# A change to a kernel

A Trainium2 kernel in raw Bass. Each change is traced through the code before it is run; then its result is given, and at the end why.

## The inputs

The reference program's inputs, by name, type and shape:

~~~text
x: float32 [8, 512, 256]
ctx_512: float32 [8, 1024, 128]
L0_attn_conv_w: float32 [256, 1, 3, 3]
L0_attn_pe_w: float32 [256, 256]
L0_attn_qkv_w: float32 [768, 256]
L0_attn_out_w: float32 [256, 256]
L0_xattn_Wk: float32 [256, 256]
L0_xattn_bk: float32 [256]
L0_xattn_Wq: float32 [256, 256]
L0_xattn_bq: float32 [256]
L0_xattn_Wv: float32 [256, 256]
L0_xattn_bv: float32 [256]
L0_xattn_Wck: float32 [128, 256]
L0_xattn_bck: float32 [256]
L0_xattn_Wcq: float32 [256, 256]
L0_xattn_bcq: float32 [256]
L0_xattn_Wcv: float32 [128, 256]
L0_xattn_bcv: float32 [256]
L0_xattn_Wp: float32 [256, 256]
L0_xattn_bp: float32 [256]
L0_ffn_signatures_raw: float32 [64, 256]
L0_ffn_knot_values: float32 [8]
L0_ffn_temperature: float32 [1]
L0_ffn_compress_w1: float32 [256, 64]
L0_ffn_compress_b1: float32 [64]
L0_ffn_compress_w2: float32 [64, 2]
L0_ffn_compress_b2: float32 [2]
L0_ffn_spline_w1: float32 [64, 2, 16]
L0_ffn_spline_b1: float32 [64, 16]
L0_ffn_spline_w2: float32 [64, 16, 1]
L0_ffn_spline_b2: float32 [64, 1]
L0_ffn_directions: float32 [64, 256]
L0_ffn_norm_gamma: float32 [256]
L0_ffn_norm_beta: float32 [256]
L0_ffn_output_scale: float32 [1]
~~~

## The kernel

This version passes the check below. Parts that the changes do not touch are left out, as marked.

~~~python
import concourse.bass as bass
from concourse import mybir
from contextlib import ExitStack
class Steps:
    def __init__(self, sem, per_batch, b):
        self.sem, self.per_batch, self.b, self.n = sem, per_batch, b, 0
    def mark(self, instruction):
        instruction.then_inc(self.sem, 1)
        self.n += 1
    def wait(self, engine):
        engine.wait_ge(self.sem, self.b * self.per_batch + self.n)
    def end(self):
        assert self.n == self.per_batch, (self.n, self.per_batch)
def decoder_layer(nc, x, xT, ctxT, conv_w, peT, qkvT, outT, Wk, bk, Wq, bq, Wv, bv, Wck, bck, Wcq, bcq,
                  Wcv, bcv, Wp, bp, signatures, knots, temperature, cw1, cb1, cw2, cb2, sw1, sb1, sw2, sb2,
                  directions, gamma, beta, output_scale, out):
    fp32 = mybir.dt.float32
    bf16 = mybir.dt.bfloat16
    ALU = mybir.AluOpType
    ACT = mybir.ActivationFunctionType
    AX = mybir.AxisListType
    B, S, D = x.shape
    CC, SC = ctxT.shape[1:]
    H, HD, P = 16, 16, 128
    KD = D // P
    NT = S // P
    NC = SC // P
    RH = S // H
    TILES = signatures.shape[0]
    CL, TPC = 8, TILES // 8
    NK = knots.shape[0]
    HID = cw1.shape[1]
    G = sw1.shape[2]
    SCALE = 1.0 / HD ** 0.5
    SHIFT = 6 * HD
    ROWS = SHIFT + 3
    RUNS = [(0, 3, 0, 0), (3, 2, 1, 0), (5, 1, 2, 0)]
    MASKED = -1.0e30
    EPS = 1e-5
    ST = CL + TILES
    T_W1 = D
    T_B1 = T_W1 + 2 * G
    T_W2 = T_B1 + G
    T_B2 = T_W2 + G
    TABLE = T_B2 + 1
    SELF, CROSS = 0, 1
    GROUP = 32
    ROUNDS = [[(CROSS, 0, 0), (CROSS, 1, 1), (CROSS, 2, 2), (SELF, 0, 3)],
              [(CROSS, 3, 0), (CROSS, 4, 1), (CROSS, 5, 2), (SELF, 1, 3)],
              [(CROSS, 6, 0), (CROSS, 7, 1), (SELF, 2, 3), (SELF, 3, 3)]]
    SCORES = [(CROSS, 0), (CROSS, 1), (CROSS, 2), (CROSS, 3), (CROSS, 4), (SELF, 3), (SELF, 2), (SELF, 1), (SELF, 0),
              (CROSS, 5), (CROSS, 6), (CROSS, 7)]
    FIRST_SCORES = [(SELF, j) for j in range(4)] + [(CROSS, j) for j in range(8)]
    SELF_MAXIMA = 9
    GROUP_TILES = [[(k, t) for r in ROUNDS for k, t, g in r if g == group] for group in range(4)]
    UNITS = 10
    PART_BUFS = 4
    FIRST = 1
    PV_FIRST = 5
    DVE_STEPS = 100
    SIG_STEPS = 20
    POOL_STEPS = 4
    ctx = ExitStack()
    with ctx:
        def sb(name, shape, dt=fp32):
            return ctx.enter_context(nc.sbuf_tensor(name, shape, dt))
        def sem(name):
            return ctx.enter_context(nc.semaphore(name))
# ... lines 69 to 72 left out
        wq_sb, wk_sb, wv_sb = sb("wq_sb", [P, KD, D]), sb("wk_sb", [P, KD, D]), sb("wv_sb", [P, KD, D])
        wcq_sb, wck_sb, wcv_sb = sb("wcq_sb", [P, KD, D]), sb("wck_sb", [P, D]), sb("wcv_sb", [P, D])
        wp_sb = sb("wp_sb", [P, KD, D])
        bq_col, bk_col = sb("bq_col", [P, KD]), sb("bk_col", [P, KD])
        bcq_col, bck_col = sb("bcq_col", [P, KD]), sb("bck_col", [P, KD])
# ... lines 78 to 97 left out
        featB = sb("featB", [P, KD, S])
        x_res = sb("x_res", [P, NT, D])
# ... lines 100 to 106 left out
        q_self, k_self = sb("q_self", [P, H, S], bf16), sb("k_self", [P, H, S], bf16)
        q_cross, k_cross = sb("q_cross", [P, H, S], bf16), sb("k_cross", [P, H, SC], bf16)
# ... lines 109 to 115 left out
        work = sb("work", [P, 6144])
# ... lines 117 to 130 left out
        parts = work[:, 0:3072].bitcast(bf16).rearrange("p (a s n) -> p a s n", a=PART_BUFS, s=3)
# ... lines 132 to 134 left out
        N = NT * ST
        def piece(i, n, t=NT):
            return work[:, 512 * i:512 * i + n].rearrange("p (t n) -> p t n", t=t)
# ... lines 138 to 150 left out
        bank = ctx.enter_context(nc.psum_tensor("bank", [P, 8, 512], fp32))
        def bankb(i, n=1):
            return bank[:, i:i + n, :].rearrange("p a n -> p (a n)").bitcast(bf16)
        waited = {e: sem(f"waited_{n}") for n, e in (("pe", nc.tensor), ("dve", nc.vector), ("pool", nc.gpsimd), ("sp", nc.sync))}
        w_in, x_in, xn_in, ctx_in = sem("w_in"), sem("x_in"), sem("xn_in"), sem("ctx_in")
        const_ready, init_step = sem("const_ready"), sem("init_step")
# ... lines 157 to 162 left out
        n1_step, p1_ready, p1_tr, p1_evac = sem("n1_step"), sem("p1_ready"), sem("p1_tr"), sem("p1_evac")
        o1_mm, o1_evac = sem("o1_mm"), sem("o1_evac")
        feat_tr, feat_evac = sem("feat_tr"), sem("feat_evac")
        out_mm, res_done = sem("out_mm"), sem("res_done")
        ln_stats, ln_rstd, ln_done = sem("ln_stats"), sem("ln_rstd"), sem("ln_done")
        pj_mm, pj_hi, pj_rest, pj_mid, pj_parts = (sem(n) for n in ("pj_mm", "pj_hi", "pj_rest", "pj_mid", "pj_parts"))
        stack_in = [sem("stack_in_self"), sem("stack_in_cross")]
        qk1_out = [sem(f"qk1_out{i}") for i in range(4)]
        parts_out = [sem(f"parts_out{i}") for i in range(PART_BUFS)]
        vj_mm, vj_evac = sem("vj_mm"), sem("vj_evac")
        s_mm, max_done = sem("s_mm"), sem("max_done")
        cross_max, q1_ready = sem("cross_max"), sem("q1_ready")
        parts_ready = [sem("parts_self"), sem("parts_cross")]
        max_tr = [sem("max_tr_self"), sem("max_tr_cross")]
        max_rows, m_step = sem("max_rows"), sem("m_step")
        sT_mm, pT_ready = sem("sT_mm"), sem("pT_ready")
# ... lines 179 to 183 left out
        out_dma = sem("out_dma")
        def own_wait(engine):
            engine.sem_inc(waited[engine], 1)
        def wide(w):
            return w.rearrange("(k p) n -> p k n", p=P)
# ... lines 189 to 197 left out
                   (cb1_col[:], cb1.rearrange("(p o) -> p o", o=1)), (cw2_sb[:], cw2),
                   (cb2_row[:], cb2.partition_broadcast(P)), (table[:, 0:D], directions),
                   (table[:, T_W1:T_B1], sw1.rearrange("t i g -> t (i g)")), (table[:, T_B1:T_W2], sb1),
                   (table[:, T_W2:T_B2], sw2.rearrange("t g o -> t (g o)")), (table[:, T_B2:TABLE], sb2)]
        W_IN = 16 * len(weights)
        unit_list = [(k_cross, 0, 0), (k_cross, 1, 0), (k_cross, 0, S), (k_cross, 1, S),
                     (q_self, 0, 0), (q_self, 1, 0), (k_self, 0, 0), (k_self, 1, 0), (q_cross, 0, 0), (q_cross, 1, 0)]
        unit_bias = [bck_col, bck_col, bck_col, bck_col, bq_col, bq_col, bk_col, bk_col, bcq_col, bcq_col]
        CTX_UNITS = 4
        SELF_UNITS = range(4, 8)
        STACK_IN = (16 * len(RUNS) * len(SELF_UNITS), 16 * len(RUNS) * (UNITS - len(SELF_UNITS)))
        PAIRS, CTX_PAIRS = (NT + NC) // 2, NC // 2
        HT = H // KD
        def parts_stored(b, u):
            per_batch = len(range(u % PART_BUFS, UNITS, PART_BUFS))
            return (b * per_batch + u // PART_BUFS + 1) * 16
        qk_dram = nc.dram_tensor("qk_dram", (2 * KD, P, S), bf16, kind="Internal").ap()
        parts_dram = nc.dram_tensor("parts_dram", (UNITS, 3, P, S), bf16, kind="Internal").ap()
        block = ctx.enter_context(nc.Block())
        @block.sync
        def _(sp):
            for primed in (qk1_in, out_dma):
                sp.sem_inc(primed, FIRST)
            for dst, src in weights:
                sp.dma_start(dst, src).then_inc(w_in, 16)
            def load_x(b):
                sp.wait_ge(conv_done, FIRST + b * KD)
                for k in range(KD):
                    sp.dma_start(xT_pad[:, k, 1:S + 1], xT[b, k * P:(k + 1) * P, :]).then_inc(x_in, 16)
            def chunks(b):
                sp.wait_ge(sT_mm, FIRST + b * H * 8)
                own_wait(nc.sync)
                sp.wait_ge(s_mm, FIRST + b * H * 12)
                own_wait(nc.sync)
                for i in range(2 * KD):
                    sp.wait_ge(qk_evac, b * 2 * KD + i + 1)
                    sp.dma_start(qk_dram[i], qk_nat[:, i, :]).then_inc(qk1_out[i], 16)
                for i in range(2 * KD):
                    sp.wait_ge(qk1_out[i], b * 16 + 16)
                    dst = (q1_chunks if i < KD else k1T)[0:HD, 8 * (i % KD):8 * (i % KD) + 8, :]
                    sp.dma_start(dst, qk_dram[i].rearrange("(c j) s -> j c s", j=HD)).then_inc(qk1_in, 16)
            def batch(b, last=False):
                sp.wait_ge(vj_mm, FIRST + b * PAIRS)
                own_wait(nc.sync)
                sp.wait_ge(pj_mm, FIRST + b * UNITS)
                own_wait(nc.sync)
                sp.dma_start(ctx_sb[:], ctxT[b]).then_inc(ctx_in, 16)
                sp.wait_ge(ln_done, FIRST + b * 4)
                sp.dma_start(x_res[:], x[b].rearrange("(t p) d -> p t d", p=P)).then_inc(xn_in, 16)
                if not last:
                    load_x(b + 1)
                sp.wait_ge(s1_mm, (b + 1) * H * NT)
                own_wait(nc.sync)
                for u in range(UNITS + 1):
                    if u < UNITS:
                        sp.wait_ge(pj_parts, b * UNITS + u + 1)
                        sp.dma_start(parts_dram[u].rearrange("s p n -> p s n"), parts[:, u % PART_BUFS]).then_inc(parts_out[u % PART_BUFS], 16)
                    if u > 0:
                        stack, m, c0 = unit_list[u - 1]
                        sp.wait_ge(parts_out[(u - 1) % PART_BUFS], parts_stored(b, u - 1))
                        for group, n, q_part, k_part in RUNS:
                            dst = stack[HD * group:HD * (group + n), HT * m:HT * (m + 1), c0:c0 + S]
                            if stack is q_self or stack is q_cross:
                                dst = dst.rearrange("p h n -> p (h n)")
                                src = parts_dram[u - 1, q_part].rearrange("(j h) n -> j (h n)", h=HT).unsqueeze(0).broadcast_to([n, HD, HT * S])
                            else:
                                src = parts_dram[u - 1, k_part:k_part + n].rearrange("s (j h) n -> (s j) h n", h=HT)
                            sp.dma_start(dst, src).then_inc(stack_in[SELF if u - 1 in SELF_UNITS else CROSS], 16)
                if not last:
                    chunks(b + 1)
                sp.wait_ge(ln_done, FIRST + 4 * (b + 1))
                sp.dma_start(out[b].rearrange("(t p) d -> p t d", p=P), y_sb[:]).then_inc(out_dma, 16)
            sp.wait_ge(const_ready, 1)
            load_x(0)
            chunks(0)
            with sp.Fori(0, B - 1) as b:
                batch(b)
            batch(B - 1, last=True)
            sp.wait_ge(out_dma, FIRST + 16 * B)
        @block.gpsimd
        def _(pool):
# ... lines 279 to 281 left out
            def init(ins):
                ins.then_inc(init_step, 1)
                n[0] += 1
                pool.wait_ge(init_step, n[0])
# ... lines 286 to 312 left out
            def first_values(b):
                pool.wait_ge(v_evac, b * 2 + 2)
                own_wait(nc.gpsimd)
                for q in range(4):
                    for a in range(4):
                        src = v_nat[RH * q:RH * (q + 1), :, :].rearrange("p g (t a j) -> p g t a j", t=4, a=4)[:, :, :, a, :]
                        dst = v1[RH * a:RH * (a + 1), :, :, :].rearrange("p (g q) t j -> p g q t j", q=4)[:, :, q]
                        nc.gpsimd.tensor_copy(dst, src).then_inc(v1_ready, 1)
                pool.wait_ge(v1_ready, (b + 1) * 16)
                own_wait(nc.gpsimd)
            def batch(b, last=False):
                def rstd(k):
                    pool.wait_ge(ln_stats, b * 16 + 4 * k + 4)
                    own_wait(nc.gpsimd)
                    nc.gpsimd.tensor_scalar(ln_var[:], mv[:, :, 1], EPS, None, ALU.add).then_inc(pool_step, 1)
                    pool.wait_ge(pool_step, b * POOL_STEPS + k + 1)
                    nc.gpsimd.tensor_tensor(ln_r[:], ln_var[:], minus_half[:], ALU.pow).then_inc(ln_rstd, 1)
# ... lines 330 to 375 left out
        def _(act):
# ... lines 377 to 380 left out
            def first_qk(b, *tiles):
                for i in tiles:
                    act.wait_ge(qk_mm, b * 2 * KD + i + 1)
                    if i == 0:
                        act.wait_ge(qk1_in, FIRST + b * 16 * 2 * KD)
                    nc.scalar.copy(qk_nat[:, i, :], bank[:, 6 + i % 2, :]).then_inc(qk_evac, 1)
            def first_v(b):
                for i in range(2):
                    act.wait_ge(v_mm, b * 2 + i + 1)
                    nc.scalar.copy(v_nat[:, 2 * i:2 * i + 2, :].rearrange("p a n -> p (a n)"), bank[:, 4 + i, :]).then_inc(v_evac, 1)
            def first_queries(b):
                act.wait_ge(qk1_in, FIRST + (b + 1) * 16 * 2 * KD)
                for q in range(4):
                    nc.scalar.copy(q1T[0:HD, S * 4 * q:S * 4 * (q + 1)].rearrange("p (s c) -> p c s", c=16),
                                   q1_chunks[:, :, P * q:P * (q + 1)]).then_inc(q1_ready, 1)
            def batch(b, last=False):
                def exp1(h, p):
                    u = b * H + h
                    act.wait_ge(s1_neg, u + 1)
                    if not (isinstance(h, int) and h == 0):
                        act.wait_ge(p1_tr, FIRST + u - 1)
                    for t in range(NT):
                        nc.scalar.activation(e1[:, p, t, :], s1[:, p, t, :], ACT.Exp, bias=neg1[:, p, t:t + 1],
                                             scale=SCALE, accum_out=den1[:, p, t:t + 1]).then_inc(e1_ready, 1)
                def evac1(h):
                    u = b * H + h
                    act.wait_ge(p1_tr, FIRST + u + 1)
                    act.wait_ge(o1_mm, FIRST + u)
                    for i in range(2):
                        nc.scalar.copy(p1T[:, 2 * i:2 * i + 2, :].rearrange("p a n -> p (a n)"), bankb(4 + i)).then_inc(p1_evac, 1)
# ... lines 411 to 418 left out
                evac1(H - 1)
                def features(k, dst, src):
                    act.wait_ge(feat_tr, b * 4 + k + 1)
                    nc.scalar.copy(dst[:].rearrange("p k n -> p (k n)"), src).then_inc(feat_evac, 1)
                def high(u):
                    m = unit_list[u][1]
                    act.wait_ge(pj_mm, FIRST + b * UNITS + u + 1)
                    if u == 0:
                        act.wait_ge(pv_mm, PV_FIRST + b * 4 * H)
                    elif u >= PART_BUFS:
                        act.wait_ge(parts_out[u % PART_BUFS], parts_stored(b, u - PART_BUFS))
                    nc.scalar.activation(parts[:, u % PART_BUFS, 0, :], bank[:, 4 + u % 4, :], ACT.Identity,
                                         bias=unit_bias[u][:, m:m + 1], scale=1.0).then_inc(pj_hi, 1)
                def middle(u):
                    act.wait_ge(pj_rest, b * UNITS + u + 1)
                    nc.scalar.copy(parts[:, u % PART_BUFS, 1, :], rest[:, u % 3, :]).then_inc(pj_mid, 1)
                features(0, featA, bankb(3))
                high(0)
                for u in range(1, UNITS):
                    if u == CTX_UNITS:
                        middle(u - 1)
                        features(1, featB, bank[:, 0:2, :].rearrange("p a n -> p (a n)"))
                        high(u)
                    else:
                        high(u)
                        middle(u - 1)
                middle(UNITS - 1)
                def probabilities(kind, h, p):
                    n = b * H + h
                    for u in range(4):
                        act.wait_ge(sT_mm, FIRST + n * 8 + 4 * kind + u + 1)
                        c = 2 + 2 * (u % 2)
                        if kind == SELF:
                            nc.scalar.activation(pT_self[p][:, u, P * u:S], bank[:, c, 0:S - P * u], ACT.Exp,
                                                 scale=SCALE).then_inc(pT_ready, 1)
                        else:
                            nc.scalar.activation(pT_cross[:, 2 * u:2 * u + 2, :], bank[:, c:c + 2, :], ACT.Exp,
                                                 scale=SCALE).then_inc(pT_ready, 1)
                def groups(h):
                    act.wait_ge(pv_mm, PV_FIRST + (b * H + h) * 4 + 4)
                    nc.scalar.copy(o_groups, bank[:, 6, :]).then_inc(pv_evac, 1)
                def head(h, p):
                    probabilities(SELF, h, p)
                    groups(h - 1)
                    probabilities(CROSS, h, p)
                probabilities(SELF, 0, 0)
                probabilities(CROSS, 0, 0)
                with act.Fori(0, H // 2 - 1) as i:
                    for n in range(2):
                        head(i * 2 + (n + 1), (n + 1) % 2)
                head(H - 1, 1)
                groups(H - 1)
# ... lines 471 to 474 left out
                features(3, featB, bank[:, 2:4, :].rearrange("p a n -> p (a n)"))
                act.wait_ge(route_mm, b + 1)
                nc.scalar.activation(gate_in.rearrange("p (t n) -> p t n", t=NT), bank[:, 0, 0:N].rearrange("p (t n) -> p t n", t=NT),
                                     ACT.Exp, scale=temp[:, 2:3]).then_inc(gate_exp, 1)
                act.wait_ge(gelu_in, b + 1)
                nc.scalar.activation(hT, bank[0:HID, 1, :], ACT.Gelu, bias=cb1_col[:, 0:1], scale=1.0).then_inc(gelu_done, 1)
                if not last:
                    first_qk(b + 1, 2, 3)
                    first_queries(b + 1)
                act.wait_ge(comp_b, b + 1)
                nc.scalar.activation(comp, comp_in, ACT.Tanh).then_inc(comp_done, 1)
                act.wait_ge(expert_tr, b + 1)
                nc.scalar.copy(expertT, bank[0:TILES, 3, :]).then_inc(expert_evac, 1)
            first_qk(0, 0, 1, 2, 3)
# ... lines 489 to 494 left out
        def _(dve):
# ... lines 496 to 501 left out
            def link(ins):
                ins.then_inc(sig_ready, 1)
                setup[0] += 1
                dve.wait_ge(sig_ready, setup[0])
# ... lines 506 to 510 left out
            SIG_NAT = setup[0]
# ... lines 512 to 525 left out
            def convolve(b):
                dve.wait_ge(x_in, b * 16 * KD + 16 * KD)
                for k in range(KD):
                    nc.vector.tensor_scalar(xs[:, k, :], xT_pad[:, k, 0:S], conv_sb[:, k, 0:1], None, ALU.mult).then_inc(conv_step, 1)
                    dve.wait_ge(conv_step, (b * KD + k) * 2 + 1)
                    nc.vector.scalar_tensor_tensor(xs[:, k, :], xT_pad[:, k, 1:S + 1], conv_sb[:, k, 1:2],
                                                   xs[:, k, :], ALU.mult, ALU.add).then_inc(conv_step, 1)
                    dve.wait_ge(conv_step, (b * KD + k) * 2 + 2)
                    nc.vector.scalar_tensor_tensor(xs[:, k, :], xT_pad[:, k, 2:S + 2], conv_sb[:, k, 2:3],
                                                   xs[:, k, :], ALU.mult, ALU.add).then_inc(conv_done, 1)
            def add_position(b):
                dve.wait_ge(pe_mm, b * KD + KD)
                for k in range(KD):
                    nc.vector.tensor_tensor(xs[:, k, :], bank[:, 4 + k, :], xs[:, k, :], ALU.add).then_inc(xs_ready, 1)
            def batch(b, last=False):
                st = Steps(dve_step, DVE_STEPS, b)
                def do(ins):
                    st.mark(ins)
                    st.wait(dve)
                def layernorm(k, src, dst):
                    for t in range(NT):
                        st.mark(nc.vector.bn_stats(stats[:, t, :], src[:, t, :]))
                    st.wait(dve)
                    own_wait(nc.vector)
                    for t in range(NT):
                        nc.vector.bn_aggr(mv[:, t, :], stats[:, t, :]).then_inc(ln_stats, 1)
                    dve.wait_ge(ln_stats, b * 16 + 4 * k + 4)
                    dve.wait_ge(ln_rstd, b * 4 + k + 1)
                    for t in range(NT):
                        ins = nc.vector.tensor_scalar(dst[:, t, :], src[:, t, :], mv[:, t, 0:1], ln_r[:, t:t + 1],
                                                      ALU.subtract, ALU.mult)
                        if t < NT - 1:
                            st.mark(ins)
                        else:
                            ins.then_inc(ln_done, 1)
                    st.wait(dve)
                    dve.wait_ge(ln_done, FIRST + b * 4 + k + 1)
                def scores1(h, p):
                    u = b * H + h
                    for t in range(NT):
                        dve.wait_ge(s1_mm, u * 4 + t + 1)
                        nc.vector.tensor_scalar(s1[:, p, t, :], bank[:, t, :], 1.0, None, ALU.mult, ALU.max,
                                                accum_out=max1[:, p, t:t + 1]).then_inc(s1_evac, 1)
                    dve.wait_ge(s1_evac, u * 4 + 4)
                    nc.vector.tensor_scalar(neg1[:, p, :], max1[:, p, :], -SCALE, None, ALU.mult).then_inc(s1_neg, 1)
                def norm1(h, p):
                    u = b * H + h
                    dve.wait_ge(e1_ready, u * 4 + 4)
                    nc.vector.tensor_copy(denb1[:, p, :], den1[:, p, :]).then_inc(n1_step, 1)
                    dve.wait_ge(n1_step, u * 2 + 1)
                    nc.vector.reciprocal(rden1[:, p, :], denb1[:, p, :]).then_inc(n1_step, 1)
                    dve.wait_ge(n1_step, u * 2 + 2)
                    for t in range(NT):
                        nc.vector.tensor_scalar(e1[:, p, t, :], e1[:, p, t, :], rden1[:, p, t:t + 1], None,
                                                ALU.mult).then_inc(p1_ready, 1)
                def out1(h):
                    u = b * H + h
                    dve.wait_ge(o1_mm, FIRST + u + 1)
                    nc.vector.tensor_copy(o_nat[:, :, bass.ts(h, HD)],
                                          bank[:, 6, 0:NT * HD].rearrange("p (t j) -> p t j", t=NT)).then_inc(o1_evac, 1)
                scores1(0, 0)
                scores1(1, 1)
# ... lines 588 to 596 left out
                out1(H - 1)
                def remainder(u):
                    m = unit_list[u][1]
                    dve.wait_ge(pj_hi, b * UNITS + u + 1)
                    if u >= 3:
                        dve.wait_ge(pj_parts, b * UNITS + u - 2)
                    nc.vector.scalar_tensor_tensor(rest[:, u % 3, :], bank[:, 4 + u % 4, :], unit_bias[u][:, m:m + 1],
                                                   parts[:, u % PART_BUFS, 0, :], ALU.add, ALU.subtract).then_inc(pj_rest, 1)
                def lowest(u):
                    dve.wait_ge(pj_mid, b * UNITS + u + 1)
                    nc.vector.tensor_tensor(parts[:, u % PART_BUFS, 2, :], rest[:, u % 3, :], parts[:, u % PART_BUFS, 1, :],
                                            ALU.subtract).then_inc(pj_parts, 1)
                def values(i):
                    dve.wait_ge(vj_mm, FIRST + b * PAIRS + i + 1)
                    row, t = (bcv_row, NT + 2 * i) if i < CTX_PAIRS else (bv_row, 2 * (i - CTX_PAIRS))
                    nc.vector.tensor_tensor(v_all[:, t:t + 2, :, 0:HD], bank[:, 2 + i % 2, :].rearrange("p (t h j) -> p t h j", t=2, h=H),
                                            row[:].rearrange("p (h j) -> p h j", h=H).unsqueeze(1).broadcast_to([P, 2, H, HD]),
                                            ALU.add).then_inc(vj_evac, 1)
                remainder(0)
                remainder(1)
                lowest(0)
                dve.wait_ge(xn_in, b * 16 + 16)
                for i in range(2):
                    dve.wait_ge(out_mm, b * 4 + i + 1)
                    nc.vector.tensor_tensor(x_res[:, 2 * i:2 * i + 2, :].rearrange("p a n -> p (a n)"),
                                            x_res[:, 2 * i:2 * i + 2, :].rearrange("p a n -> p (a n)"), bank[:, i, :],
                                            ALU.add).then_inc(res_done, 1)
                dve.wait_ge(res_done, b * 2 + 2)
                layernorm(0, x_res, x_res)
                for u in range(2, CTX_UNITS):
                    remainder(u)
                    lowest(u - 1)
                lowest(CTX_UNITS - 1)
                for i in range(CTX_PAIRS):
                    values(i)
                remainder(CTX_UNITS)
                for u in range(CTX_UNITS + 1, UNITS):
                    remainder(u)
                    lowest(u - 1)
                lowest(UNITS - 1)
                for i in range(CTX_PAIRS, PAIRS):
                    values(i)
                def maxima(h, p, i, order=SCORES):
                    kind, j = order[i]
                    n = b * H + h
                    if kind == SELF and j == (3 if order is SCORES else 0):
                        dve.wait_ge(parts_ready[SELF], FIRST + n)
                    if kind == CROSS and j == 0 and order is SCORES:
                        dve.wait_ge(cross_max, FIRST + n - 1)
                    dve.wait_ge(s_mm, FIRST + n * 12 + i + 1)
                    if kind == SELF:
                        nc.vector.tensor_reduce(max_self[:, j:j + 1], bank[:, i % 2, 0:P * (j + 1)], AX.X, ALU.max).then_inc(max_done, 1)
                    else:
                        nc.vector.tensor_reduce(max_half[:, p, j // 2, j % 2:j % 2 + 1], bank[:, i % 2, :], AX.X, ALU.max).then_inc(max_done, 1)
                def cross_top(h, p):
                    n = b * H + h
                    dve.wait_ge(max_done, n * 12 + 12)
                    dve.wait_ge(parts_ready[CROSS], FIRST + n)
                    nc.vector.tensor_tensor(max_cross[:], max_half[:, p, :, 0], max_half[:, p, :, 1], ALU.max).then_inc(cross_max, 1)
                def put_rows(kind, h):
                    dve.wait_ge(max_tr[kind], FIRST + b * H + h + 1)
                    stack = q_self if kind == SELF else q_cross
                    nc.vector.tensor_copy(stack[SHIFT:ROWS, h, :], bankb(7)[0:3, S * kind:S * (kind + 1)]).then_inc(max_rows, 1)
                def finish(h):
                    n = b * H + h
                    dve.wait_ge(o_mm, n + 1)
                    o = bank[:, 6, 0:NT * 2 * (HD + 1)].rearrange("p (t k j) -> p t k j", t=NT, k=2)
                    nc.vector.reciprocal(rec[:], o[:, :, :, HD]).then_inc(y_step, 1)
                    dve.wait_ge(y_step, n * 2 + 1)
                    nc.vector.tensor_tensor(y_tmp[:], o[:, :, :, 0:HD], rec[:].unsqueeze(3).broadcast_to([P, NT, 2, HD]),
                                            ALU.mult).then_inc(y_done, 1)
                    dve.wait_ge(y_done, FIRST + n + 1)
                    nc.vector.tensor_tensor(y_sb[:, :, bass.ts(h, HD)], y_tmp[:, :, 0, :], y_tmp[:, :, 1, :],
                                            ALU.add).then_inc(y_step, 1)
                def head(h, p, first=False, last=False):
                    def next_maxima(*places):
                        if not last:
                            for i in places:
                                maxima(h + 1, 1 - p, i)
                    next_maxima(0)
                    cross_top(h, p)
                    next_maxima(1, 2, 3)
                    put_rows(CROSS, h)
                    next_maxima(4, 5, 6, 7, 8, 9, 10)
                    if not first:
                        finish(h - 1)
                    if not last:
                        put_rows(SELF, h + 1)
                    next_maxima(11)
# ... lines 686 to 697 left out
                def over_tiles(row):
                    return row[:].unsqueeze(1).broadcast_to([P, NT, D])
# ... lines 700 to 724 left out
                def first_max(values, eq, pick):
                    do(nc.vector.tensor_reduce(top, values, AX.X, ALU.max))
                    do(nc.vector.tensor_tensor(eq, values, top.unsqueeze(2).broadcast_to([P, NT, CL]), ALU.is_equal))
                    do(nc.vector.tensor_tensor(eq, eq, first_weight[:].unsqueeze(1).broadcast_to([P, NT, CL]), ALU.mult))
                    do(nc.vector.tensor_reduce(best, eq, AX.X, ALU.max))
                    do(nc.vector.tensor_tensor(pick, eq, best.unsqueeze(2).broadcast_to([P, NT, CL]), ALU.is_equal))
# ... lines 731 to 748 left out
                def column(i):
                    return comp[:, :, i:i + 1].broadcast_to([P, NT, G])
# ... lines 751 to 775 left out
        def _(pe):
# ... lines 777 to 788 left out
            def project(dst, lhsT, rhs, tiles=KD):
                for k in range(tiles):
                    last = mm(dst, lhsT(k), rhs(k), start=(k == 0), stop=(k == tiles - 1))
                return last
            def position(b):
                pe.wait_ge(conv_done, FIRST + b * KD + KD)
                for m in range(KD):
                    project(bank[:, 4 + m, :], lambda k: pe_sb[:, k, P * m:P * (m + 1)], lambda k: xs[:, k, :]).then_inc(pe_mm, 1)
            def first_qk(b, *tiles):
                for i in tiles:
                    if i >= 2:
                        pe.wait_ge(qk_evac, b * 2 * KD + i - 1)
                    project(bank[:, 6 + i % 2, :], lambda k: qkv_sb[:, k, P * i:P * (i + 1)], lambda k: xs[:, k, :]).then_inc(qk_mm, 1)
            def first_v(b):
                for i in range(NT):
                    last = project(bank[:, 4 + i // 2, D * (i % 2):D * (i % 2 + 1)], lambda k: xs[:, k, P * i:P * (i + 1)],
                                   lambda k: qkv_sb[:, k, 2 * D:3 * D])
                    if i % 2:
                        last.then_inc(v_mm, 1)
            def batch(b, last_batch=False):
                def scores1(h, static):
                    u = b * H + h
                    for t in range(NT):
                        if not static:
                            pe.wait_ge(s1_evac, u * 4 + (t - 3))
                        mm(bank[:, t, :], q1T[:, bass.ds(h * S + P * t, P)],
                           k1T[:, :, bass.ts(h, RH)], start=True, stop=True).then_inc(s1_mm, 1)
                def transpose1(h, p):
                    u = b * H + h
                    pe.wait_ge(p1_evac, FIRST + u * 2)
                    for t in range(NT):
                        pe.wait_ge(p1_ready, FIRST + u * 4 + t + 1)
                        for j in range(4):
                            last = nc.tensor.transpose(bankb(4, 2)[:, S * j + P * t:S * j + P * (t + 1)],
                                                       e1[:, p, t, P * j:P * (j + 1)], identb[:])
                    last.then_inc(p1_tr, 1)
                def pv1(h):
                    u = b * H + h
                    pe.wait_ge(p1_evac, FIRST + u * 2 + 2)
                    pe.wait_ge(o1_evac, FIRST + u)
                    for t in range(NT):
                        for j in range(4):
                            last = mm(bank[:, 6, HD * t:HD * (t + 1)], p1T[:, j, P * t:P * (t + 1)], v1[:, h, j, :],
                                      start=(j == 0), stop=(j == 3))
                    last.then_inc(o1_mm, 1)
# ... lines 834 to 841 left out
                def head1(h, p):
                    if not (isinstance(h, int) and h == H - 1):
                        scores1(h + 1, False)
                    pv1(h - 2)
                    transpose1(h - 1, 1 - p)
# ... lines 847 to 860 left out
                def token_out(w):
                    for t in range(NT):
                        last = project(bank[:, t // 2, D * (t % 2):D * (t % 2 + 1)], lambda k: featA[:, k, P * t:P * (t + 1)],
                                       lambda k: w[:, k, :])
                        if t % 2:
                            last.then_inc(out_mm, 1)
                def to_features(src, first_bank):
                    for t in range(NT):
                        for k in range(KD):
                            last = nc.tensor.transpose(bank[:, first_bank + k, P * t:P * (t + 1)], src[:, t, P * k:P * (k + 1)], ident[:])
                    last.then_inc(feat_tr, 1)
                def unit(u):
                    stack, m, c0 = unit_list[u]
                    if u >= 4:
                        pe.wait_ge(pj_rest, b * UNITS + u - 3)
                    dst = bank[:, 4 + u % 4, :]
                    if u < CTX_UNITS:
                        mm(dst, wck_sb[:, P * m:P * (m + 1)], ctx_sb[:, c0:c0 + S], start=True, stop=True).then_inc(pj_mm, 1)
                    else:
                        w = (wq_sb, wk_sb, wcq_sb)[(u - CTX_UNITS) // 2]
                        project(dst, lambda k: w[:, k, P * m:P * (m + 1)], lambda k: featB[:, k, :]).then_inc(pj_mm, 1)
                def values(i):
                    if i >= 2:
                        pe.wait_ge(vj_evac, b * PAIRS + i - 1)
                    for half in range(2):
                        dst = bank[:, 2 + i % 2, D * half:D * (half + 1)]
                        if i < CTX_PAIRS:
                            t = 2 * i + half
                            last = mm(dst, ctx_sb[:, P * t:P * (t + 1)], wcv_sb[:], start=True, stop=True)
                        else:
                            t = 2 * (i - CTX_PAIRS) + half
                            last = project(dst, lambda k: featB[:, k, P * t:P * (t + 1)], lambda k: wv_sb[:, k, :])
                    last.then_inc(vj_mm, 1)
                pe.wait_ge(ctx_in, b * 16 + 16)
                unit(0)
                unit(1)
                pe.wait_ge(feat_evac, b * 4 + 1)
                token_out(out_sb)
                unit(2)
                unit(3)
                values(0)
                values(1)
                pe.wait_ge(ln_done, FIRST + b * 4 + 1)
                to_features(x_res, 0)
                values(2)
                values(3)
                pe.wait_ge(feat_evac, b * 4 + 2)
                for u in range(CTX_UNITS, UNITS):
                    unit(u)
                for i in range(CTX_PAIRS, PAIRS):
                    values(i)
                def scores(h, i, order=SCORES, static=False):
                    kind, j = order[i]
                    if not (static and i < 2):
                        pe.wait_ge(max_done, (b * H + h) * 12 + i - 1)
                    if kind == SELF:
                        n = P * (j + 1)
                        mm(bank[:, i % 2, 0:n], q_self[0:SHIFT, h, P * j:n], k_self[0:SHIFT, h, 0:n], start=True, stop=False)
                        mm(bank[:, i % 2, P * j:n], identb[:], mask_q[:], start=False, stop=True).then_inc(s_mm, 1)
                    else:
                        mm(bank[:, i % 2, :], q_cross[0:SHIFT, h, P * (j // 2):P * (j // 2 + 1)],
                           k_cross[0:SHIFT, h, S * (j % 2):S * (j % 2 + 1)], start=True, stop=True).then_inc(s_mm, 1)
                def max_transpose(kind, h):
                    n = b * H + h
                    pe.wait_ge(parts_ready[kind], FIRST + n + 1)
                    pe.wait_ge(max_rows, FIRST + n * 2 + kind)
                    for t in range(NT):
                        last = nc.tensor.transpose(bankb(7)[0:3, S * kind + P * t:S * kind + P * (t + 1)],
                                                   max_parts[:, kind, t, :], identb[:])
                    last.then_inc(max_tr[kind], 1)
                def scoresT(kind, h, u, static=False):
                    n = b * H + h
                    if u == 0:
                        pe.wait_ge(max_rows, FIRST + n * 2 + kind + 1)
                    if not (static and kind == SELF and u < 2):
                        pe.wait_ge(pT_ready, n * 8 + 4 * kind + u - 1)
                    c = 2 + 2 * (u % 2)
                    if kind == SELF:
                        w = S - P * u
                        mm(bank[:, c, 0:w], k_self[0:ROWS, h, P * u:P * (u + 1)], q_self[0:ROWS, h, P * u:S], start=True, stop=False)
                        mm(bank[:, c, 0:P], identb[:], mask_k[:], start=False, stop=True).then_inc(sT_mm, 1)
                    else:
                        for i in range(2):
                            t = 2 * u + i
                            last = mm(bank[:, c + i, :], k_cross[0:ROWS, h, P * t:P * (t + 1)], q_cross[0:ROWS, h, :], start=True, stop=True)
                        last.then_inc(sT_mm, 1)
# ... lines 947 to 962 left out
                def sum_groups(h):
                    pe.wait_ge(pv_evac, b * H + h + 1)
                    w = 2 * (HD + 1)
                    for t in range(NT):
                        last = mm(bank[:, 6, w * t:w * (t + 1)], o_groups[:, P * t:P * (t + 1)], gather_groups[:],
                                  start=True, stop=True)
                    last.then_inc(o_mm, 1)
                def head(h, p, first=False, last=False):
                    def next_scores(*places):
                        if not last:
                            for i in places:
                                scores(h + 1, i)
                    def outputs(r):
                        if not first:
                            pv(h - 1, 1 - p, r)
                    scoresT(SELF, h, 0, first)
                    next_scores(0)
                    scoresT(SELF, h, 1, first)
                    next_scores(1)
                    outputs(0)
                    next_scores(2)
                    scoresT(SELF, h, 2, first)
                    next_scores(3)
                    outputs(1)
                    max_transpose(CROSS, h)
                    scoresT(SELF, h, 3, first)
                    next_scores(4)
                    outputs(2)
                    next_scores(5)
                    scoresT(CROSS, h, 0)
                    next_scores(6, 7)
                    scoresT(CROSS, h, 1)
                    next_scores(8, 9)
                    scoresT(CROSS, h, 2)
                    next_scores(10)
                    if not first:
                        sum_groups(h - 1)
                    if not last:
                        max_transpose(SELF, h + 1)
                    scoresT(CROSS, h, 3)
                    next_scores(11)
                pe.wait_ge(stack_in[SELF], (b + 1) * STACK_IN[SELF])
                pe.wait_ge(vj_evac, (b + 1) * PAIRS)
                for i in range(4):
                    scores(0, i, FIRST_SCORES, static=True)
                pe.wait_ge(stack_in[CROSS], (b + 1) * STACK_IN[CROSS])
                for i in range(4, 12):
                    scores(0, i, FIRST_SCORES)
                max_transpose(SELF, 0)
                head(0, 0, first=True)
                with pe.Fori(0, H // 2 - 1) as i:
                    for p in range(2):
                        head(i * 2 + (p + 1), (p + 1) % 2)
                head(H - 1, 1, last=True)
                for r in range(len(ROUNDS)):
                    pv(H - 1, 1, r)
                sum_groups(H - 1)
# ... lines 1020 to 1034 left out
                last.then_inc(route_mm, 1)
                project(bank[0:HID, 1, :], lambda k: cw1_sb[:, k, :], lambda k: featB[:, k, :]).then_inc(gelu_in, 1)
                if not last_batch:
                    first_qk(b + 1, 2, 3)
# ... lines 1039 to 1042 left out
                pe.wait_ge(expert_ready, b * NT + NT)
                own_wait(nc.tensor)
                for t in range(NT):
                    last = nc.tensor.transpose(bank[0:TILES, 3, P * t:P * (t + 1)], expert[:, t, :], ident[:])
# ... lines 1047 to 1063 left out
_OUT = ((8, 512, 256), "float32")
def kernel(**inputs):
# ... lines 1066 to 1070 left out
    def attn(n):
        return given["L0_attn_" + n]
# ... lines 1073 to 1085 left out
    args = [nc.dram_tensor(n, a.shape, mybir.dt.from_np(a.dtype), kind="ExternalInput").ap() for n, a in arrays.items()]
    out = nc.dram_tensor("out", _OUT[0], mybir.dt.float32, kind="ExternalOutput").ap()
# ... lines 1088 to 1090 left out
~~~

## The check

Each version is built for the chip and then run in the instruction-level simulator with its race detector on. The run must end, and the outputs must be finite and agree with the reference within bounds. A version can fail by a data race, a semaphore race, a deadlock, NaN or inf, wrong values, a read of memory that it has not written, or a refusal by the build. The simulator fills memory that was never written with NaN and refuses most reads of bytes that still belong to an earlier tile.

## Change 1, to the kernel above

~~~diff
--- before.py
+++ after.py
@@ -43,7 +43,7 @@
     T_W2 = T_B1 + G
     T_B2 = T_W2 + G
     TABLE = T_B2 + 1
-    SELF, CROSS = 0, 1
+    SELF, CROSS, LATER = 0, 1, 2
     GROUP = 32
     ROUNDS = [[(CROSS, 0, 0), (CROSS, 1, 1), (CROSS, 2, 2), (SELF, 0, 3)],
               [(CROSS, 3, 0), (CROSS, 4, 1), (CROSS, 5, 2), (SELF, 1, 3)],
@@ -166,7 +166,7 @@
         out_mm, res_done = sem("out_mm"), sem("res_done")
         ln_stats, ln_rstd, ln_done = sem("ln_stats"), sem("ln_rstd"), sem("ln_done")
         pj_mm, pj_hi, pj_rest, pj_mid, pj_parts = (sem(n) for n in ("pj_mm", "pj_hi", "pj_rest", "pj_mid", "pj_parts"))
-        stack_in = [sem("stack_in_self"), sem("stack_in_cross")]
+        stack_in = [sem("stack_in_self"), sem("stack_in_cross"), sem("stack_in_later")]
         qk1_out = [sem(f"qk1_out{i}") for i in range(4)]
         parts_out = [sem(f"parts_out{i}") for i in range(PART_BUFS)]
         vj_mm, vj_evac = sem("vj_mm"), sem("vj_evac")
@@ -201,11 +201,12 @@
                    (table[:, T_W2:T_B2], sw2.rearrange("t g o -> t (g o)")), (table[:, T_B2:TABLE], sb2)]
         W_IN = 16 * len(weights)
         unit_list = [(k_cross, 0, 0), (k_cross, 1, 0), (k_cross, 0, S), (k_cross, 1, S),
-                     (q_self, 0, 0), (q_self, 1, 0), (k_self, 0, 0), (k_self, 1, 0), (q_cross, 0, 0), (q_cross, 1, 0)]
-        unit_bias = [bck_col, bck_col, bck_col, bck_col, bq_col, bq_col, bk_col, bk_col, bcq_col, bcq_col]
+                     (q_self, 0, 0), (k_self, 0, 0), (q_cross, 0, 0), (q_self, 1, 0), (k_self, 1, 0), (q_cross, 1, 0)]
+        unit_bias = [bck_col] * 4 + [bq_col, bk_col, bcq_col] * 2
         CTX_UNITS = 4
-        SELF_UNITS = range(4, 8)
-        STACK_IN = (16 * len(RUNS) * len(SELF_UNITS), 16 * len(RUNS) * (UNITS - len(SELF_UNITS)))
+        unit_in = [stack_in[CROSS]] * 4 + [stack_in[SELF], stack_in[SELF], stack_in[CROSS]] + [stack_in[LATER]] * 3
+        def stacks_loaded(b, group):
+            return (b + 1) * 16 * len(RUNS) * unit_in.count(stack_in[group])
         PAIRS, CTX_PAIRS = (NT + NC) // 2, NC // 2
         HT = H // KD
         def parts_stored(b, u):
@@ -262,7 +263,7 @@
                                 src = parts_dram[u - 1, q_part].rearrange("(j h) n -> j (h n)", h=HT).unsqueeze(0).broadcast_to([n, HD, HT * S])
                             else:
                                 src = parts_dram[u - 1, k_part:k_part + n].rearrange("s (j h) n -> (s j) h n", h=HT)
-                            sp.dma_start(dst, src).then_inc(stack_in[SELF if u - 1 in SELF_UNITS else CROSS], 16)
+                            sp.dma_start(dst, src).then_inc(unit_in[u - 1], 16)
                 if not last:
                     chunks(b + 1)
                 sp.wait_ge(ln_done, FIRST + 4 * (b + 1))
@@ -436,8 +437,8 @@
                 high(0)
                 for u in range(1, UNITS):
                     if u == CTX_UNITS:
+                        features(1, featB, bank[:, 0:2, :].rearrange("p a n -> p (a n)"))
                         middle(u - 1)
-                        features(1, featB, bank[:, 0:2, :].rearrange("p a n -> p (a n)"))
                         high(u)
                     else:
                         high(u)
@@ -542,7 +543,7 @@
                 def do(ins):
                     st.mark(ins)
                     st.wait(dve)
-                def layernorm(k, src, dst):
+                def layernorm(k, src, dst, meanwhile=None):
                     for t in range(NT):
                         st.mark(nc.vector.bn_stats(stats[:, t, :], src[:, t, :]))
                     st.wait(dve)
@@ -550,6 +551,8 @@
                     for t in range(NT):
                         nc.vector.bn_aggr(mv[:, t, :], stats[:, t, :]).then_inc(ln_stats, 1)
                     dve.wait_ge(ln_stats, b * 16 + 4 * k + 4)
+                    if meanwhile:
+                        meanwhile()
                     dve.wait_ge(ln_rstd, b * 4 + k + 1)
                     for t in range(NT):
                         ins = nc.vector.tensor_scalar(dst[:, t, :], src[:, t, :], mv[:, t, 0:1], ln_r[:, t:t + 1],
@@ -613,8 +616,6 @@
                                             row[:].rearrange("p (h j) -> p h j", h=H).unsqueeze(1).broadcast_to([P, 2, H, HD]),
                                             ALU.add).then_inc(vj_evac, 1)
                 remainder(0)
-                remainder(1)
-                lowest(0)
                 dve.wait_ge(xn_in, b * 16 + 16)
                 for i in range(2):
                     dve.wait_ge(out_mm, b * 4 + i + 1)
@@ -622,19 +623,22 @@
                                             x_res[:, 2 * i:2 * i + 2, :].rearrange("p a n -> p (a n)"), bank[:, i, :],
                                             ALU.add).then_inc(res_done, 1)
                 dve.wait_ge(res_done, b * 2 + 2)
-                layernorm(0, x_res, x_res)
+                def second_unit():
+                    remainder(1)
+                    lowest(0)
+                layernorm(0, x_res, x_res, second_unit)
                 for u in range(2, CTX_UNITS):
                     remainder(u)
                     lowest(u - 1)
                 lowest(CTX_UNITS - 1)
-                for i in range(CTX_PAIRS):
-                    values(i)
+                values(0)
+                values(1)
                 remainder(CTX_UNITS)
                 for u in range(CTX_UNITS + 1, UNITS):
                     remainder(u)
                     lowest(u - 1)
                 lowest(UNITS - 1)
-                for i in range(CTX_PAIRS, PAIRS):
+                for i in range(2, PAIRS):
                     values(i)
                 def maxima(h, p, i, order=SCORES):
                     kind, j = order[i]
@@ -877,7 +881,7 @@
                     if u < CTX_UNITS:
                         mm(dst, wck_sb[:, P * m:P * (m + 1)], ctx_sb[:, c0:c0 + S], start=True, stop=True).then_inc(pj_mm, 1)
                     else:
-                        w = (wq_sb, wk_sb, wcq_sb)[(u - CTX_UNITS) // 2]
+                        w = (wq_sb, wk_sb, wcq_sb)[(u - CTX_UNITS) % 3]
                         project(dst, lambda k: w[:, k, P * m:P * (m + 1)], lambda k: featB[:, k, :]).then_inc(pj_mm, 1)
                 def values(i):
                     if i >= 2:
@@ -893,21 +897,18 @@
                     last.then_inc(vj_mm, 1)
                 pe.wait_ge(ctx_in, b * 16 + 16)
                 unit(0)
-                unit(1)
                 pe.wait_ge(feat_evac, b * 4 + 1)
                 token_out(out_sb)
-                unit(2)
-                unit(3)
+                for u in range(1, CTX_UNITS):
+                    unit(u)
                 values(0)
                 values(1)
                 pe.wait_ge(ln_done, FIRST + b * 4 + 1)
                 to_features(x_res, 0)
-                values(2)
-                values(3)
                 pe.wait_ge(feat_evac, b * 4 + 2)
                 for u in range(CTX_UNITS, UNITS):
                     unit(u)
-                for i in range(CTX_PAIRS, PAIRS):
+                for i in range(2, PAIRS):
                     values(i)
                 def scores(h, i, order=SCORES, static=False):
                     kind, j = order[i]
@@ -1001,16 +1002,20 @@
                         max_transpose(SELF, h + 1)
                     scoresT(CROSS, h, 3)
                     next_scores(11)
-                pe.wait_ge(stack_in[SELF], (b + 1) * STACK_IN[SELF])
+                pe.wait_ge(stack_in[SELF], stacks_loaded(b, SELF))
                 pe.wait_ge(vj_evac, (b + 1) * PAIRS)
                 for i in range(4):
                     scores(0, i, FIRST_SCORES, static=True)
-                pe.wait_ge(stack_in[CROSS], (b + 1) * STACK_IN[CROSS])
+                pe.wait_ge(stack_in[CROSS], stacks_loaded(b, CROSS))
                 for i in range(4, 12):
                     scores(0, i, FIRST_SCORES)
                 max_transpose(SELF, 0)
                 head(0, 0, first=True)
-                with pe.Fori(0, H // 2 - 1) as i:
+                with pe.Fori(0, HT // 2 - 1) as i:
+                    for p in range(2):
+                        head(i * 2 + (p + 1), (p + 1) % 2)
+                pe.wait_ge(stack_in[LATER], stacks_loaded(b, LATER))
+                with pe.Fori(HT // 2 - 1, H // 2 - 1) as i:
                     for p in range(2):
                         head(i * 2 + (p + 1), (p + 1) % 2)
                 head(H - 1, 1, last=True)
~~~

### Trace

1. Hunks in order.
 - `LATER = 2`, and a third semaphore `stack_in_later`.
 - `unit_list` and `unit_bias` reordered for units 4 to 9. `unit_in` and `stacks_loaded` replace `SELF_UNITS` and `STACK_IN`.
 - SP increments `unit_in[u - 1]`.
 - ACT: `features(1, ...)` moves ahead of `middle(3)`.
 - DVE: `layernorm` gains `meanwhile`. `remainder(1)` and `lowest(0)` move into it. `values(2)` and `values(3)` move after `lowest(9)`.
 - PE: weight index becomes `% 3`; units 1 to 3 follow `token_out` (banks 5, 6, 7); `values(2)`, `values(3)` follow the units (banks 2, 3).
 - PE: the wait before the heads is split, and the head loop is cut at `HT // 2 - 1`.

2. Do weights, biases and stacks agree? The output is (8, 512, 256), so D = 256, KD = 2, H = 16, HT = 8. Units 4 to 9 are q_self/0, k_self/0, q_cross/0, then the same with m = 1. `(u - 4) % 3` gives wq, wk, wcq, wq, wk, wcq, and the biases are bq, bk, bcq twice. They agree.

3. Do the counts agree? There are three RUNS, so a unit adds 48. `unit_in` holds CROSS for 0 to 3 and 6 (240 per batch), SELF for 4 and 5 (96), LATER for 7 to 9 (144). `stacks_loaded` asks (b+1) times each, so each wait needs the full sum. No later batch can supply an increment early: SP holds its next unit loop at `s1_mm, (b + 1) * H * NT`, which PE raises only after the prior batch's LATER wait. No partial count passes.

4. Which heads need which stacks? Head 0 uses k_cross (all four units) and m = 0 of the others. The first loop is `Fori(0, 3)`: i = 0 gives heads 1, 2; i = 2 gives heads 5, 6. Head 6 issues `scores(7)` and `max_transpose(SELF, 7)`, still m = 0. The LATER wait follows, then `Fori(3, 7)` gives heads 7, 8 up to 13, 14; head 7 issues `scores(8)`, the first m = 1 read. Parity stays `(p + 1) % 2`. Late DMAs write partitions 0 to 95 of heads 8 to 15, apart from the head 0 to 7 reads and the `SHIFT:ROWS` rows written by `put_rows`. The stacks themselves are covered.

5. Does `meanwhile` close a cycle? DVE `remainder(1)` needs `high(1)`, which needs `unit(1)`, after `token_out`, which needs only `feat_evac` 1. `lowest(0)` needs `middle(0)`, and ACT issues that right after `high(1)`. Neither needs `ln_done`. The POOL rstd starts from `ln_stats`, already raised. `remainder` and `lowest` mark no `Steps`, so 100 still holds. No cycle.

6. Does the ACT swap close one? `features(1)` needs `to_features`, hence `ln_done`, hence step 5's work, all issued by ACT earlier. `middle(3)` needs `remainder(3)`, which needs `pj_parts` 1, from `lowest(0)`. `high(4)` needs unit 0 stored, which SP issues after `lowest(0)`. `high(7)` needs unit 3 stored, after `lowest(3)`, which precedes `remainder(4)`. PE `unit(8)` needs `pj_rest` 5. The chain advances.

7. Banks. `unit(4)` reuses bank 4 after `pj_rest` 1, and ACT's read by `high(0)` precedes that remainder. `values(2)` reuses bank 2 after `vj_evac` 1, and `values(5)` bank 3 after `vj_evac` 4. Units 1 to 3 now all follow `feat_evac` 1, unit 1 later than before. `ctx_sb` is read later by `values(2)` and `values(3)`, but its reload waits for `vj_mm` of all six pairs. These are guarded.

8. Which waits vanished with the old full CROSS wait? Formerly 240 + 48 covered units 8 and 9, and SELF covered 4 to 7. So before the fifth score, PE knew every unit's stack load had landed, hence every `parts_dram[u]` store had finished reading `parts`. Now PE knows only units 0 to 6. The stores of units 7, 8, 9 read slots 3, 0, 1 of `parts`, that is, fp32 columns 2304:3072, 0:768 and 768:1536 of `work`. Does anything write those columns before head 7?

9. Candidates are ACT's `pT_self[p]` and `pT_cross`, written from head 0. Their definitions are left out. A clue is in `high(0)`: `act.wait_ge(pv_mm, PV_FIRST + b * 4 * H)`, placed just before the first write of `parts`. The pv matmuls read the probabilities, so a wait on the prior batch's pv before writing `parts` points to the same bytes. By size, two pT_self of 4×512 bf16 take 2048 fp32 columns and pT_cross of 8×512 bf16 takes 2048, 4096 in all. Inside `work` (6144) at least 1024 of them fall within 0:3072, more than slot 2's 768, so slots 0, 1 or 3 would be touched.

10. Is there another order between those stores and the exps? `vj_evac` at (b+1)*6 puts DVE past `lowest(9)`: the producers are done, not the store DMAs. ACT's own `parts_out` waits end with `high(9)`, which covers unit 5. The unit 6 load, counted in CROSS, is issued after store 7 is issued, but stores 8 and 9 come later. The Trainium skill's DMA page orders one DMA against anything else only through its full completion semaphore. `parts_out` for 7 to 9 is awaited only by SP, and LATER reaches PE only after head 6. So `probabilities(SELF, 0, 0)` and `probabilities(CROSS, 0, 0)` would write with no edge from those reads. The twelve scores and their maxima take time, but time is not an order. This remains open and likely.

11. Other matters: one more semaphore is small against the 256 on the core, of which some are reserved. The `unit_in.count` comparison rests on handle equality, which is ordinary Python. DRAM reuse of `parts_dram` in the next batch stands behind the LATER wait through `s1_mm`.

12. Weighing: stacks, counts, banks and chains hold. The one exposed place is `work`, where stores of units 7 to 9 lose their order against the probability writes of heads 0 to 6. The overlap rests on the `pv_mm` wait in `high(0)`, as the layout lines are left out. The forecast is a data race between those DMA reads and ACT's exp writes; should the probabilities lie outside `work`, the version would pass, the riskiest read being `scores(8)`, closed by `pe.wait_ge(stack_in[LATER], stacks_loaded(b, LATER))`.

Verdict before the run: it fails with a data race (chance of passing: 42 in 100).

### Result

The version failed with a data race.

~~~text
RaceCondition: Single-core race (core 0)
WRITE(work) without proper synchronization with prior op READ(work) that updates parts_out0 to 48, but this WRITE only waited on parts_out0 >= 32. The prior op is SDMA packets on HWDGE queue of SP (qSPDynamicHW) engines 0,1,2,3,4,5,6,7,8,9,10,11,12,13,14,15 (#76 on engine 0).
Prior Instruction I-243 :  SP DMACopy wait:S[pj_parts]>=R[SP_tmp_240] out=[dt.bfloat16@parts_dram_set+1572864:[[512, 128], [65536, 3], [1, 512]]] in=[dt.bfloat16@work_set:[[12288, 128], [512, 3], [1, 512]]] queue=qSPDynamicHW mode=Copy oob_is_err=True cce_op=AluOpType.bypass single_packet=False ant_dge_precooked=True  update:S[parts_out0]+=16
Current Instruction I-1046 : ACT Activation wait:S[sT_mm]>=R[Activation_tmp_1043] out=[dt.float32@work_set:[[6144, 128], [1, 512]]] in=[dt.float32@bank_set+1024:[[4096, 128], [1, 512]], 0, 0.25, 0] func=ActivationFunctionType.Exp  update:S[pT_ready]++1
~~~

## Trying a fix

Steps 8 to 10 found this: I-243 is unit 8's store (1572864 = 8 × 3 × 128 × 512), raising `parts_out0` to 48; I-1046, the first SELF exp, knows only `high(8)`'s 32. ACT must await the final stores of all four slots before `probabilities`, keeping the split PE waits.

~~~diff
--- before.py
+++ after.py
@@ -445,4 +445,6 @@
                         middle(u - 1)
                 middle(UNITS - 1)
+                for u in range(UNITS - PART_BUFS, UNITS):
+                    act.wait_ge(parts_out[u % PART_BUFS], parts_stored(b, u))
                 def probabilities(kind, h, p):
                     n = b * H + h
~~~

The four waits ask 32, 48, 48 and 32 for units 6 to 9 in the first batch, each slot's full count, so every store's read precedes the exps. No cycle: store 9 needs `lowest(9)`, which needs `middle(9)`, issued just before the waits. Later increments of `parts_out` follow the next batch's `high`, behind these waits. The remaining risk is a hidden fault in the later stack loads, or another writer in left-out lines. Chance of passing: 86 in 100.

The patched version passed the check.

The pass confirms that awaiting the last stores before the first `probabilities` removes the race; the patched version was not run on a chip. It is a cure that keeps the split waits but gives up the overlap of the last stores with the first exps. The unit 6 wait is not needed, since the CROSS count covers that store. The forecast's "32, 48, 48 and 32 for units 6 to 9" should read 32, 32, 48, 48.

## Why change 1 failed

The deciding rule, as the Trainium skill's DMA page has it, is that only the full completion increment shows that a DMA is done, so an engine that writes over its source must be ordered after that count, or after something else that shows that the reads have finished, such as the completion of later packets in each of the same rings.

Before the change the full stack waits on PE protected `work`: each load follows SP's wait on its unit's store. A chip has no other order here and could store probability bytes as unit 8. How often that would happen was not measured.

The trace in hindsight. Steps 8 and 10 decided it. The store of unit 9 lacks the same order. The store of unit 7 is issued ahead of the unit 6 loads that CROSS counts, and in a ring that both use, a load's write comes after that store's read. The message names neither store, and whether their slots are overwritten rests on the layout lines left out.

Step 10 is too strict in "only through its full completion semaphore": within one ring a later packet's write also comes after an earlier packet's read. No DMA issued after store 8 or 9 was awaited before the first exps, so the forecast did not depend on it.

Step 9 is false in "two pT_self of 4×512 bf16 take 2048 fp32 columns": the message prints that output as `dt.float32`, so one 4×512 buffer alone would take 2048. Its sum of 4096, and the 1024 drawn from it, fall too. The overlap there was a guess over left-out layout lines, helped by the `pv_mm` wait in `high(0)`. The message settles it for slot 0: the write starts at offset 0 of `work`, where that slot begins.

Step 4 is false in "Head 0 uses k_cross (all four units)": units 1 and 3 have m = 1 and fill heads 8 to 15, so head 0 reads only units 0 and 2. PE still waits for all four, so the forecast did not depend on it. The patched version passed with the split waits and the cut head loop in place, and no second fault showed.

To carry over. When a wait for all loads is split so that some come later, list what else the full wait proved, such as the staging stores having finished reading. Check that each reuse of the staging bytes is still ordered after those reads.
